# Earlier and denser start of the GCN layer inside the edge-counting loop: four early block sums, a new block order, and a one-trip-per-group x preparation schedule

A Trainium2 kernel in raw Bass, reviewed for correctness before it was run.

## The reference

~~~python
import numpy as np
import jax
import jax.numpy as jnp
def _softmax(x, axis=-1):
    return jax.nn.softmax(x, axis=axis)
def _gelu(x):
    return jax.nn.gelu(x, approximate=True)
def _silu(x):
    return jax.nn.silu(x)
def _sigmoid(x):
    return jax.nn.sigmoid(x)
def _layernorm(x, axis=-1, eps=1e-05):
    m = jnp.mean(x, axis=axis, keepdims=True)
    v = jnp.var(x, axis=axis, keepdims=True)
    return (x - m) / jnp.sqrt(v + eps)
def _scatter_add(tgt, idx, src, axis=0):
    return tgt.at[idx].add(src)
def _segment_sum(src, seg, n):
    return jax.ops.segment_sum(src, seg, n)
kernel_name = 'mk_gnn_resnorm_d2_gnn_r32_d59480'
def setup_inputs(seed: int=0):
    np.random.seed(seed)
    _w = jnp.asarray
    def _rec_inputs():
        import jax
        import jax.numpy as jnp
        _gk = jax.random.key(seed)
        x = -0.000202 + 1 * jax.random.normal(jax.random.fold_in(_gk, 1), (3125, 128), jnp.float32)
        src = jax.random.randint(jax.random.fold_in(_gk, 2), (100000,), 0, 3125, jnp.int32)
        dst = jax.random.randint(jax.random.fold_in(_gk, 3), (100000,), 0, 3125, jnp.int32)
        _o = jnp.argsort(dst, stable=True)
        src = src[_o]
        dst = dst[_o]
        edge_type_8 = jax.random.randint(jax.random.fold_in(_gk, 12), (100000,), 0, 8, jnp.int32)
        return (x, src, dst, edge_type_8)
    x, src, dst, edge_type_8 = _rec_inputs()
    def _L0_gnn_setup():
        import jax, jax.numpy as jnp
        import numpy as np
        N = 50000
        E = 25000
        DIN, DH, DOUT, DCTX = (128, 128, 128, 64)
        def gcn_conv(x, src, dst, W, b):
            n = x.shape[0]
            h = x @ W
            loop = jnp.arange(n, dtype=src.dtype)
            s = jnp.concatenate([src, loop])
            d = jnp.concatenate([dst, loop])
            deg = jax.ops.segment_sum(jnp.ones(s.shape, h.dtype), d, num_segments=n)
            dinv = jax.lax.rsqrt(jnp.maximum(deg, 1.0))
            norm = dinv[s] * dinv[d]
            msgs = h[s] * norm[:, None]
            return jax.ops.segment_sum(msgs, d, num_segments=n) + b
        key = jax.random.key(seed)
        ks = jax.random.split(key, 8)
        x = jax.random.normal(ks[0], (N, DIN), jnp.float32)
        edge_index = jax.random.randint(ks[1], (2, E), 0, N, dtype=jnp.int64)
        ctx = jax.random.normal(ks[2], (1, DCTX), jnp.float32)
        init = lambda k, shp, fan: jax.random.normal(k, shp, jnp.float32) / np.sqrt(fan).astype(np.float32)
        W1 = init(ks[3], (DIN, DH), DIN)
        b1 = jnp.zeros((DH,), jnp.float32)
        W2 = init(ks[4], (DH, DOUT), DH)
        b2 = jnp.zeros((DOUT,), jnp.float32)
        Wg = init(ks[5], (DCTX, DOUT), DCTX)
        bg = jnp.zeros((DOUT,), jnp.float32)
        Wb = init(ks[6], (DCTX, DOUT), DCTX)
        return {'x': x, 'ctx': ctx, 'W1': W1, 'b1': b1, 'W2': W2, 'b2': b2, 'Wg': Wg, 'bg': bg, 'Wb': Wb, 'edge_index': edge_index}
    _L0_gnn_all = _L0_gnn_setup()
    _L0_gnn_in = {k: v for k, v in _L0_gnn_all.items() if k in ('ctx', 'W1', 'b1', 'W2', 'b2', 'Wg', 'bg', 'Wb')}
    del _L0_gnn_all
    def _L1_gnn_setup():
        import jax, jax.numpy as jnp
        import numpy as np
        N_ENT = 3125
        def _rgcn_layer(x, W, SW, b, src, dst, rel):
            xt = jnp.einsum('nd,rde->rne', x, W)
            msg = xt[rel, src]
            agg = jax.ops.segment_sum(msg, dst, num_segments=x.shape[0])
            return jax.nn.relu(agg + x @ SW + b)
        key = jax.random.key(seed)
        ks = jax.random.split(key, 8)
        d, R, E = (128, 8, 18750)
        scale = 1.0 / np.sqrt(d)
        return {'entity_emb': jax.random.normal(ks[0], (N_ENT, d), dtype=jnp.float32), 'w1': jax.random.normal(ks[1], (R, d, d), dtype=jnp.float32) * scale, 'sl1': jax.random.normal(ks[2], (d, d), dtype=jnp.float32) * scale, 'b1': jnp.zeros((d,), dtype=jnp.float32), 'w2': jax.random.normal(ks[3], (R, d, d), dtype=jnp.float32) * scale, 'sl2': jax.random.normal(ks[4], (d, d), dtype=jnp.float32) * scale, 'b2': jnp.zeros((d,), dtype=jnp.float32), 'edge_index': jax.random.randint(ks[5], (2, E), 0, N_ENT, dtype=jnp.int64), 'edge_type': jax.random.randint(ks[6], (E,), 0, R, dtype=jnp.int64)}
    _L1_gnn_all = _L1_gnn_setup()
    _L1_gnn_in = {k: v for k, v in _L1_gnn_all.items() if k in ('w1', 'sl1', 'b1', 'w2', 'sl2', 'b2')}
    del _L1_gnn_all
    return {'x': x, 'src': src, 'dst': dst, 'edge_type_8': edge_type_8, 'L0_gnn_ctx': _L0_gnn_in['ctx'], 'L0_gnn_W1': _L0_gnn_in['W1'], 'L0_gnn_b1': _L0_gnn_in['b1'], 'L0_gnn_W2': _L0_gnn_in['W2'], 'L0_gnn_b2': _L0_gnn_in['b2'], 'L0_gnn_Wg': _L0_gnn_in['Wg'], 'L0_gnn_bg': _L0_gnn_in['bg'], 'L0_gnn_Wb': _L0_gnn_in['Wb'], 'L1_gnn_w1': _L1_gnn_in['w1'], 'L1_gnn_sl1': _L1_gnn_in['sl1'], 'L1_gnn_b1': _L1_gnn_in['b1'], 'L1_gnn_w2': _L1_gnn_in['w2'], 'L1_gnn_sl2': _L1_gnn_in['sl2'], 'L1_gnn_b2': _L1_gnn_in['b2']}
def reference(x, src, dst, edge_type_8, L0_gnn_ctx, L0_gnn_W1, L0_gnn_b1, L0_gnn_W2, L0_gnn_b2, L0_gnn_Wg, L0_gnn_bg, L0_gnn_Wb, L1_gnn_w1, L1_gnn_sl1, L1_gnn_b1, L1_gnn_w2, L1_gnn_sl2, L1_gnn_b2):
    import jax
    import jax.numpy as jnp
    def _L0_gnn_ref(x, ctx, W1, b1, W2, b2, Wg, bg, Wb, edge_index):
        import jax, jax.numpy as jnp
        import numpy as np
        N = 50000
        E = 25000
        DIN, DH, DOUT, DCTX = (128, 128, 128, 64)
        def gcn_conv(x, src, dst, W, b):
            n = x.shape[0]
            h = x @ W
            loop = jnp.arange(n, dtype=src.dtype)
            s = jnp.concatenate([src, loop])
            d = jnp.concatenate([dst, loop])
            deg = jax.ops.segment_sum(jnp.ones(s.shape, h.dtype), d, num_segments=n)
            dinv = jax.lax.rsqrt(jnp.maximum(deg, 1.0))
            norm = dinv[s] * dinv[d]
            msgs = h[s] * norm[:, None]
            return jax.ops.segment_sum(msgs, d, num_segments=n) + b
        src, dst = (edge_index[0], edge_index[1])
        gate = jax.nn.sigmoid(ctx @ Wg + bg)
        bias = ctx @ Wb
        h = jax.nn.leaky_relu(gcn_conv(x, src, dst, W1, b1), negative_slope=0.2)
        out = gcn_conv(h, src, dst, W2, b2)
        return out * gate + bias
    def _L1_gnn_ref(entity_emb, w1, sl1, b1, w2, sl2, b2, edge_index, edge_type):
        import jax, jax.numpy as jnp
        import numpy as np
        N_ENT = 3125
        def _rgcn_layer(x, W, SW, b, src, dst, rel):
            xt = jnp.einsum('nd,rde->rne', x, W)
            msg = xt[rel, src]
            agg = jax.ops.segment_sum(msg, dst, num_segments=x.shape[0])
            return jax.nn.relu(agg + x @ SW + b)
        src, dst = (edge_index[0], edge_index[1])
        x = _rgcn_layer(entity_emb, w1, sl1, b1, src, dst, edge_type)
        x = _rgcn_layer(x, w2, sl2, b2, src, dst, edge_type)
        return x
    edge_index = jnp.stack([src, dst])
    x = _layernorm(x + _L0_gnn_ref(x, L0_gnn_ctx, L0_gnn_W1, L0_gnn_b1, L0_gnn_W2, L0_gnn_b2, L0_gnn_Wg, L0_gnn_bg, L0_gnn_Wb, edge_index), axis=-1)
    x = _layernorm(x + _L1_gnn_ref(x, L1_gnn_w1, L1_gnn_sl1, L1_gnn_b1, L1_gnn_w2, L1_gnn_sl2, L1_gnn_b2, edge_index, edge_type_8), axis=-1)
    return x
_drawn_inputs = setup_inputs
def setup_inputs(seed=0):
    import zlib
    import numpy as np
    out = dict(_drawn_inputs(seed))
    spreads = {'L0_gnn_b1': (0.0, 0.287),
     'L0_gnn_b2': (0.0, 0.1),
     'L0_gnn_bg': (0.0, 0.8),
     'L1_gnn_b1': (0.0, 0.708),
     'L1_gnn_b2': (0.0, 2.0)}
    factors = {'L0_gnn_W1': 8.0, 'L0_gnn_Wg': 3.507}
    for name, (base, spread) in spreads.items():
        noise = np.random.default_rng([zlib.crc32(name.encode()), seed]).standard_normal(out[name].shape)
        drawn = base * np.exp(spread * noise) if base else spread * noise
        out[name] = jnp.asarray(drawn.astype(out[name].dtype))
    for name, factor in factors.items():
        out[name] = (out[name] * factor).astype(out[name].dtype)
    return out
~~~

## The kernel before

This version passed the check below.

Parts that the change does not touch are left out, as marked.

~~~python
import concourse.bass as bass
from concourse import mybir
from contextlib import ExitStack
N_NODES, D, R, CTX = 3125, 128, 8, 64
E = 100000
P = 128
TILES = -(-N_NODES // P)
NP = TILES * P
LAST = N_NODES - (TILES - 1) * P
BATCH = 1024
CH = BATCH // P
NB = -(-E // BATCH)
TAIL = E - (NB - 1) * BATCH
FULL = 96
CHUNKS = -(-E // P)
W = 64
PASSES = NP // W
NO_NODE = 8191
LN_EPS = 1e-5
SLOPE = 0.2
BANK = 512
NBLK = -(-NP // BANK)
PARTS = 3
EARLY_SUMS = 3
BLOCK_ORDER = ((2, 3, 4, NBLK - 1, NBLK - 2, 0, 1), (1, 0, *range(2, NBLK)))
BLOCK_BUFFER = ((0, 1, 0, 0, 1, 0, 1), (1, 0, *(b % 2 + 1 - 2 * (b % 2) for b in range(2, NBLK))))
FEATURES_AFTER = {3: (0, 1), 4: (2, 3), 5: (4,), 6: (5,)}
PAIR = 2
GROUPS = -(-NP // (PAIR * P))
STRIPS = GROUPS * P
GKEYS = PAIR * TILES
CELLS = CH * GKEYS
UNITS = NP // (PAIR * CH)
UNIT_BLOCK = BANK // (PAIR * CH)
PAIRS = UNITS // 2
GROUP_PAIRS = P // (2 * CH)
HOT_RING = 2
PREP_SETS = ((0,), (1, 2), (3, 4, 5, 6), (7, 8, 9, 10, 11, 12))
FIRST_COLS = -(-CHUNKS // P)
EARLY = len(PREP_SETS[0]) * P
HALF = 32
HCOLS = HALF * R
RSTRIP = 2 * PAIR
HSTRIPS = HALF // RSTRIP
RKEYS = R * TILES
RCELLS = PAIR * RKEYS
USED, MADE = 36, 48
LAST_BLOCK = 256
RGROUPS = -(-MADE * HALF // (PAIR * P))
RSTRIPS = RGROUPS * P
PER_CHUNK = 4
BACK, WIN = 32, 64
GATHERS, ONEHOTS, HOTS, RINGS = 6, 4, 3, 4
AHEAD = 3
QUAD = 4 * HALF
STAGES3 = 4
STAGES = 8
TBANKS = 6
FAST_STAGES, FAST_BANKS = 6, 4
WIN_BANK = 6
DST, ROW, SRC, EDGE_ARRAYS = range(4)
EDGE_COLS = NB * CH
assert NB * BATCH >= E and NB % 2 == 0 and NP % W == 0 and CELLS <= BANK and RCELLS <= BANK
assert NBLK % 2 == 1 and UNITS % 2 == 0
assert USED % 4 == 0 and MADE % 4 == 0 and E // N_NODES * PER_CHUNK == P
assert tuple(g for s in PREP_SETS for g in s) == tuple(range(GROUPS))
assert E % P and PER_CHUNK * (CHUNKS - 1) - BACK + WIN >= N_NODES
def block_width(b):
    return min(BANK, NP - b * BANK)
class Gathers:
    def __init__(self, first_node):
# ... lines 72 to 80 left out
        for q, (a, b) in enumerate(self.blocks):
            for c in range(self.first, CHUNKS):
                base = PER_CHUNK * c - BACK
                if base + WIN > a and base < b:
                    batch = (c - self.first) // CH
                    slot = max(slot, batch)
# ... lines 87 to 93 left out
class Made:
    def __init__(self, slots):
        pairs, others = USED // 2, MADE - USED
        self.buffer, self.number, self.made, self.tenant, begin = [0, 1], [0, 1], [2], [None, None], []
        for w in range(pairs):
            begin.append(HSTRIPS * len(self.number))
            own, held = 2 * ((w + 1) % 2), w - 1 if w else None
            places = [own, own + 1]
            for n in range(others * w // pairs, others * (w + 1) // pairs):
                self.buffer.append(own)
                self.number.append(USED + n)
                self.tenant.append(held)
                places = [own + 1, own]
            if w + 1 < pairs:
                for place in places:
                    self.tenant.append(held if place not in self.buffer[begin[w] // HSTRIPS:] else None)
                    self.buffer.append(place)
                    self.number.append(2 * (w + 1) + place % 2)
                self.made.append(len(self.number))
        assert len(self.number) == MADE and sorted(self.number) == list(range(MADE))
        n, gap = TILES * PARTS, 2
        begin.append(max(HSTRIPS * MADE, begin[-1] + 2 * HSTRIPS))
        self.pieces = [[] for _ in range(begin[-1])]
        for w in range(pairs):
            own = begin[w + 1] - begin[w] - gap
            for i in range(own):
# ... lines 120 to 128 left out
def spread_sums(slots):
    n, pairs, sums = TILES * PARTS, MADE // 2, []
    for s in range(slots):
        a, b = (n + n * (pairs - 1) * min(t, slots - 3) // (slots - 3) for t in (s, s + 1))
        sums.append([(j, max(a - j * n, 0), min(b - j * n, n)) for j in range(pairs) if a < (j + 1) * n and b > j * n])
    quads = [next(s for s, r in enumerate(sums) if (2 * i + 1, n) in [(j, k) for j, _, k in r]) + 1 for i in range(MADE // 4)]
    return sums, quads
def tile_order(gathers, quad_slots):
# ... lines 137 to 140 left out
    for s in range(gathers.slots):
        if waiting and waiting[0][0] <= s:
            at[s] = waiting.pop(0)[1]
    return at, [t for _, t in waiting]
# ... lines 145 to 157 left out
def gnn_kernel(nc, x, src, dst, rel, ctx_in, W1, b1, W2, b2, Wg, bg, Wb, w1, sl1, rb1, w2, sl2, rb2, out):
    f32, i32, f16, bf16 = mybir.dt.float32, mybir.dt.int32, mybir.dt.float16, mybir.dt.bfloat16
    ALU, ACT, AX = mybir.AluOpType, mybir.ActivationFunctionType, mybir.AxisListType
    table_gcn = nc.dram_tensor("table_gcn", (NP, D), f32).ap()
    tables_rel = [nc.dram_tensor(f"table_rel{n}", (NP * R, D), f32).ap() for n in range(2)]
    rcounts_dram = nc.dram_tensor("rcounts", (MADE, P, TILES * HCOLS), f16).ap()
    counts_dram = [nc.dram_tensor(f"counts{b}", (P, TILES, block_width(b)), f16).ap() for b in range(NBLK)]
    with ExitStack() as stack:
        def sb(name, shape, dt=f32):
            return stack.enter_context(nc.sbuf_tensor(name, shape, dt))
        def sem(name):
            return stack.enter_context(nc.semaphore(name))
# ... lines 170 to 223 left out
        HALF_COLS = TILES * HCOLS
        hot_mem = sb("hot_mem", [P, HALF_COLS], f16)
        PAIR_COLS = 2 * CH * P
# ... lines 227 to 261 left out
        ps = stack.enter_context(nc.psum_tensor("ps", [P, 8, BANK], f32))
# ... lines 263 to 311 left out
        XG = -(-TILES // 4)
        EDGE_LOADS, W_LOADS = 9, 14
        CTX_BANK, DEG_BANK, KEY_BANK, COUNT_BANK, FAULT_BANK = 4, 4, 6, 7, 5
        TURN_BANK, SPREAD_BANK, FEAT_BANK = 4, 5, 6
        SUM_BANK, QUAD_BANK, ROW_BANK, GATHER_BANK = 4, 5, 6, 7
# ... lines 317 to 330 left out
        def node_tiles(b):
            return range(4 * b, min(4 * b + 4, TILES))
        sum_block = [b for order in BLOCK_ORDER for b in order]
        sum_buffer = [u for buffers in BLOCK_BUFFER for u in buffers]
        RESIDENT = (*range(EARLY_SUMS + 2), NBLK, NBLK + 1)
        loads_until = [len([j for j in range(i + 1) if sum_buffer[j] == sum_buffer[i] and j not in RESIDENT]) for i in range(2 * NBLK)]
        assert all(sum_buffer[i] == sum_block[i] % 2 for i in range(EARLY_SUMS + 2)) and NBLK == 7
        normed_until, fast_rows = [], []
        for b in BLOCK_ORDER[1]:
            fast_rows.append([(t, h) for t in node_tiles(b) for h in range(2)])
            normed_until.append(sum(len(rows) for rows in fast_rows) // 2)
        def buffer_of(i):
            return blocks[:, sum_buffer[i], 0:TILES * block_width(sum_block[i])]
        def rows_before(p):
            return sum(len(rows) for rows in fast_rows[:p])
        def block_pairs(b):
            return min(UNITS, (b + 1) * UNIT_BLOCK) // 2
        def for_batches(eng, body):
# ... lines 349 to 354 left out
        def blocks_stored(eng):
            for u in range(2):
                eng.wait_ge(counts_stored[u], 16 * len(range(u, NBLK, 2)))
        def fast_tables_stored(eng):
            for s in range(FAST_STAGES):
# ... lines 360 to 364 left out
        LOOP_BATCHES = NB * PASSES
        WINDOWS = 4
# ... lines 367 to 373 left out
        TAIL_BANKS = (2, 3, ROW_BANK, 1)
        LEAD_IN, LEAD_ON = 12, 18
        assert len(tiles_left) == 2 and slots2 - 1 not in tile_at
        first_batch = {2: 0, 3: slots2}
        first_block = {2: 0, 3: len(gathers[2].blocks)}
        PAIRS2 = USED // 2
        first_pair = {2: 0, 3: PAIRS2}
        first_quad = {2: 0, 3: USED // 4}
        rows_until, counted = [], [0] * GATHERS
        for layer in (2, 3):
            for n in range(gathers[layer].slots):
                u = (first_batch[layer] + n) % GATHERS
                counted[u] += 16 * gathers[layer].chunks(n)[1]
                rows_until.append(counted[u])
        finals = sorted([(s, 0, i, range(i, i + 1)) for i, s in enumerate(quads3)]
                        + [(s, -1, q, range(a // P, b // P)) for q, ((a, b), s) in enumerate(zip(gathers[3].blocks, gathers[3].end_slot))],
                        key=lambda e: (e[0], e[1]))
        def finals_of(s):
            return [f for f, e in enumerate(finals) if e[0] == s]
        key_events = [("strips", g) for g in range(GROUPS)] + [("relations", n) for n in range(RGROUPS // 3)]
        columns_until, n = [], 0
        for kind, g in key_events:
            n += 2 if kind == "strips" and g < RGROUPS else 1
            columns_until.append(n)
        STARTS_AT, KEYS_AT, RELS_AT, FAULTS_AT, FLAG_AT = {1: 0, 2: 2, 3: 8}, {1: 4, 2: 14, 3: 19}, 26, 21, 24
        KEYS_TURNED, RELS_TURNED = {1: 5, 2: 15, 3: 20}, 28
        GATE_AT, ROOTS_AT, DIAG_AT, TURN_AT = 20, 21, 30, 32
        def early_products(h):
            n, both = TILES * PARTS + 1, []
            for i in range(EARLY_SUMS):
                at, pairs = h - block_pairs(sum_block[i]) - 1, UNIT_BLOCK // 2
                if 0 <= at < pairs:
                    both += [(i, k) for k in range(n * at // pairs, n * (at + 1) // pairs)]
            return both
        def key_events_at(h):
            at = []
            for e, (kind, g) in enumerate(key_events):
                if kind == "relations":
                    when = RELS_TURNED + g
                else:
                    n = next(i for i, groups in enumerate(PREP_SETS) if g in groups)
                    when = KEYS_TURNED[n] + PREP_SETS[n].index(g) if n else 0
                if h == when:
                    at.append(e)
            return at
        assert KEYS_TURNED[3] + len(PREP_SETS[3]) <= RELS_TURNED and RELS_TURNED + RGROUPS // 3 <= TURN_AT and FLAG_AT < TURN_AT
        def strip_pair(k):
            return made.number[k // HSTRIPS] * (HALF // PAIR) + 2 * (k % HSTRIPS)
        def halves_done(s):
            return [j for j in range(MADE) if HSTRIPS * j + HSTRIPS - 1 in made.steps[s]]
        def sums_done(pieces):
            return [w for w, _, end in pieces if end == TILES * PARTS]
        def blocks_done(layer, s):
            return [q for q, end in enumerate(gathers[layer].end_slot) if end == s]
        def ends_batch(layer, q):
            s = gathers[layer].end_slot[q]
            i = max(i for i, entry in enumerate(gathers[layer].in_slot[s]) if entry[3] == q)
            return (s, i) in gathers[layer].batch_end.values()
        def quads_done(layer, s):
            return [i for i, end in enumerate(made.quad_slot if layer == 2 else quads3) if end == s]
        def row_stored(r, h):
            return stored3[(2 * r + h) % STAGES3], 16 * ((2 * r + h) // STAGES3)
        def parts_of(tiles):
            return [parts[:, c, tiles[0]:tiles[-1] + 1, :].rearrange("p t f -> p (t f)") for c in range(PARTS)]
        def split_block(n):
            return n % XG if n < XG else BLOCK_ORDER[n // XG - 1][n % XG]
        def split_features(n):
            b = split_block(n)
# ... lines 442 to 459 left out
        def _(sp):
# ... lines 461 to 474 left out
            for tile, dram in ((dst_i, dst), (src_i, src), (rel_i, rel)):
                sp.dma_start(tile[NB - 1:NB, 0:TAIL], dram[(NB - 1) * BATCH:E].rearrange("(b e) -> b e", b=1)).then_inc(edges_loaded, 16)
            sp.wait_ge(rows_loaded[0], 32 * len(PREP_SETS[0]))
            for tile, dram in ((wg1, W1), (wg2, W2), (ws1, sl1), (ws2, sl2), (wgate, Wg), (wbias, Wb)):
                sp.dma_start(tile[:, :], dram).then_inc(weights_loaded, 16)
# ... lines 480 to 486 left out
            sp.dma_start(xn[0:LAST, TILES - 1, :], x[(TILES - 1) * P:N_NODES, :]).then_inc(x_loaded, 16)
            for b in range(NBLK):
                sp.wait_ge(units_copied, block_pairs(b))
                sp.dma_start(counts_dram[b][:, :, :].rearrange("p t n -> p (t n)"),
                             blocks[:, b % 2, 0:TILES * block_width(b)]).then_inc(counts_stored[b % 2], 16)
            def load_block(i):
                sp.wait_ge(block_summed, max(j for j in range(i) if sum_buffer[j] == sum_buffer[i]) + 1)
                sp.dma_start(buffer_of(i), counts_dram[sum_block[i]][:, :, :].rearrange("p t n -> p (t n)"))\
                    .then_inc(counts_loaded[sum_buffer[i]], 16)
            def store_table(p):
# ... lines 497 to 509 left out
            def relational():
# ... lines 511 to 526 left out
                for s in range(slots3 + 2):
# ... lines 528 to 531 left out
                    for f in finals_of(s - 2):
                        store_final(f)
                sp.wait_ge(out_stored, 16 * sum(1 + (TILES - 1 in e[3] and len(e[3]) > 1) for e in finals))
            def store_final(f):
                tiles = finals[f][3]
# ... lines 537 to 571 left out
        def _(pool):
# ... lines 573 to 609 left out
            def rest_of(slow):
# ... lines 611 to 617 left out
                if not slow:
                    pool.wait_ge(edges_copied, CH)
                    for layer in (2, 3):
# ... lines 621 to 625 left out
                        for n in range(gathers[layer].slots):
                            m = first_batch[layer] + n
                            if m >= GATHERS:
                                pool.wait_ge(batch_done, m - GATHERS + 1)
                            if layer == 3 and n >= AHEAD:
                                pool.wait_ge(batch_done, m - AHEAD + 1)
                            pool.nop(nofuse=True)
                            first, chunks = gathers[layer].chunks(n)
                            for j in range(chunks):
                                if layer == 2 and j % 2 == 0 and n >= AHEAD and made.steps[n - AHEAD]:
                                    steps = made.steps[n - AHEAD]
                                    pool.wait_ge(rstrip_counted, min(steps[0] + len(steps) * j // chunks + 1, MADE * HSTRIPS))
# ... lines 638 to 666 left out
        def _(act):
            act.wait_ge(patterns_ready, 5)
            def copy_columns(e):
                kind, n = key_events[e]
                act.wait_ge(keys_turned, e + 1)
                if kind == "strips":
                    keys = ps[:, KEY_BANK, 0:2 * P].rearrange("p (a s) -> p a s", a=2)
                    nc.scalar.activation(hot_cols[:, :, n * P:(n + 1) * P], keys, ACT.Copy).then_inc(cols_copied, 1)
                    if n < RGROUPS:
                        nc.scalar.activation(rel_cols[:, 0, n * P:(n + 1) * P], keys[:, 0, :], ACT.Copy).then_inc(cols_copied, 1)
                else:
                    nc.scalar.activation(rel_cols[:, 1, n * 3 * P:(n + 1) * 3 * P], ps[:, KEY_BANK, 0:3 * P], ACT.Copy).then_inc(cols_copied, 1)
            def evacuate_units(h):
                b, at = 2 * h // UNIT_BLOCK, 2 * h % UNIT_BLOCK * PAIR * CH
                if b >= 2 and at == 0:
                    act.wait_ge(counts_stored[b % 2], 16 * (b // 2))
                    if b - 2 in BLOCK_ORDER[0][:EARLY_SUMS]:
                        act.wait_ge(block_summed, BLOCK_ORDER[0].index(b - 2) + 1)
                act.wait_ge(unit_counted, h + 1)
                nc.scalar.activation(block_of(b)[:, :, at:at + 2 * PAIR * CH].rearrange("p t (u n) -> p t u n", u=2),
                                     ps[:, 2 * (h % 2):2 * (h % 2) + 2, 0:CELLS].rearrange("p u (n t) -> p t u n", t=TILES), ACT.Copy)\
                    .then_inc(units_copied, 1)
            def copy_early(i):
                b = sum_block[i]
                act.wait_ge(block_summed, i + 1)
                nc.scalar.activation(acc[:, b * BANK:(b + 1) * BANK], ps[:, DEG_BANK + i % 2, 0:BANK], ACT.Copy).then_inc(early_copied, 1)
# ... lines 693 to 701 left out
                if n < 2 * XG:
                    act.wait_ge(feat_done, n + 1)
                else:
                    act.wait_ge(normed, normed_until[n % XG])
                nc.scalar.activation(split_parts(n)[0], split_features(n), ACT.Copy).then_inc(high_ready, 1)
            def mid_part(n):
                act.wait_ge(rest_ready, n + 1)
                nc.scalar.activation(split_parts(n)[1], split_rest(n), ACT.Copy).then_inc(mid_ready, 1)
            for h in range(PAIRS):
                for e in key_events_at(h):
                    copy_columns(e)
                if h == GATE_AT + 1:
                    act.wait_ge(gate_product, 1)
                    nc.scalar.activation(gate[:, :], ps[:, CTX_BANK, 0:1], ACT.Sigmoid, bias=cols[:, 2:3]).then_inc(gate_ready, 1)
                if h == ROOTS_AT:
                    act.wait_ge(degrees_ready, 1)
                    nc.scalar.activation(dinv_col[:, :, :], degrees[:, :, :], ACT.Sqrt, bias=ones[:, 0:1]).then_inc(degrees_sqrt, 1)
                for g in range(XG):
                    if h == TURN_AT + 1 + 2 * g:
                        copy_x(g)
                        copy_dinv(g)
                    if h == TURN_AT + 4 + 2 * g:
                        high_part(g)
                    if h == TURN_AT + 6 + 2 * g:
                        mid_part(g)
                for i in range(EARLY_SUMS):
                    if h == block_pairs(sum_block[i]) + 1 + UNIT_BLOCK // 2:
                        copy_early(i)
                if h:
                    evacuate_units(h - 1)
            evacuate_units(PAIRS - 1)
            def rest_of(slow):
                plan = products(slow)
                if slow:
                    act.wait_ge(deg_ready, 1)
                    nc.scalar.activation(dinv[:, :], dinv[:, :], ACT.Sqrt).then_inc(deg_sqrt, 1)
                    blocks_stored(act)
                def deviation(p):
                    b = BLOCK_ORDER[1][p]
                    tiles = slice(node_tiles(b)[0], node_tiles(b)[-1] + 1)
                    act.wait_ge(var_ready, p + 1)
                    nc.scalar.activation(std[:, tiles], mv[:, tiles, 1], ACT.Sqrt, bias=eps[:, 0:1]).then_inc(std_ready, 1)
# ... lines 744 to 782 left out
                def turn_counts(k):
                    j, q = k // HSTRIPS, k % HSTRIPS
                    if q == 0 and made.stores(j):
                        act.wait_ge(halves_stored[made.buffer[j]], 16 * made.stores(j))
                        if made.tenant[j] is not None:
# ... lines 788 to 886 left out
        def _(pe):
# ... lines 888 to 894 left out
            def turn_keys(e):
# ... lines 896 to 898 left out
                if kind == "strips":
                    pe.wait_ge(keys_ready, 1 + next(i for i, groups in enumerate(PREP_SETS) if n in groups))
                    for a, rows in enumerate((src_rows, first_keys if n in PREP_SETS[0] else dst_rows)):
                        last = nc.tensor.transpose(ps[:, KEY_BANK, a * P:(a + 1) * P], rows[:, n, :], ident[:, :])
                else:
# ... lines 904 to 907 left out
            pe.wait_ge(ident_ready, 1)
            count_firsts(0, PREP_SETS[0], KEY_BANK)
            count_firsts(1, [g for groups in PREP_SETS[1:] for g in groups], COUNT_BANK)
            def count_pair(h):
                if h >= 2:
# ... lines 913 to 953 left out
            def early_product(i, k):
                b = sum_block[i]
                n, total = block_width(b), ps[:, DEG_BANK + i % 2, 0:block_width(b)]
                if k == 0:
                    pe.wait_ge(units_copied, block_pairs(b))
                    if i >= 2:
                        pe.wait_ge(early_copied, i - 1)
                if k == TILES * PARTS:
                    nc.tensor.matmul(total, layer_self[0][:, :], tin[:, b * BANK:b * BANK + n], start=False, stop=True).then_inc(block_summed, 1)
                    return
                t, c = k // PARTS, k % PARTS
                if i == 0 and t % 4 == 0 and c == 0:
                    pe.wait_ge(low_ready, t // 4 + 1)
                nc.tensor.matmul(total, parts[:, c, t, :], buffer_of(i)[:, t * n:(t + 1) * n], start=(k == 0), stop=False)
            for h in range(PAIRS):
                for e in key_events_at(h):
                    turn_keys(e)
                if h == GATE_AT:
                    find_gate()
                if h == FLAG_AT:
                    sum_faults()
                for g in range(XG):
                    if h == TURN_AT + 2 * g:
                        turn_x(g)
                        spread_dinv(g)
                    if h == TURN_AT + 3 + 2 * g:
                        pe.wait_ge(scaled, g + 1)
                        if g >= 2:
                            pe.wait_ge(rest_ready, g - 1)
                        find_features(g)
                count_pair(h)
                for i, k in early_products(h):
                    early_product(i, k)
            pe.wait_ge(units_copied, PAIRS)
            pe.wait_ge(low_ready, XG)
            def rest_of(slow):
                plan = products(slow)
                def turn_edges(c, bank):
                    arrays = EDGE_ARRAYS if slow else EDGE_ARRAYS - 1
                    for a in range(arrays):
                        last = nc.tensor.transpose(ps[:, bank, a * NB:(a + 1) * NB], edge_f[:, a, c * P:(c + 1) * P], ident[0:NB, 0:NB])
                    last.then_inc(edges_turned, 1)
                def window(u, left):
                    for j in range(CH):
# ... lines 998 to 1019 left out
                def sum_counts(i):
                    layer, b = i // NBLK, sum_block[i]
                    n = block_width(b)
                    total = ps[:, DEG_BANK + i % 2, 0:n]
                    if i < EARLY_SUMS + 2:
                        pe.wait_ge(early_copied, i - 1)
                    else:
# ... lines 1027 to 1029 left out
                    first = True
                    for s, own in enumerate(BLOCK_ORDER[0]):
                        if i == NBLK:
                            if s == 3:
                                second_features(XG - 1)
# ... lines 1035 to 1047 left out
                def turn_group_y(p):
                    if p < 2:
                        pe.wait_ge(edges_copied, CH)
                    else:
                        pe.wait_ge(xT_copied, p - 1)
                    pe.wait_ge(block_read, NBLK + p + 1)
                    turn_y(BLOCK_ORDER[1][p], WIN_BANK + p % 2)
                def turn_group_back(p):
                    pe.wait_ge(normed, normed_until[p])
                    for t in node_tiles(BLOCK_ORDER[1][p]):
                        last = nc.tensor.transpose(ps[:, WIN_BANK + p % 2, (t % 4) * P:(t % 4 + 1) * P], xn[:, t, :], ident[:, :])
                    last.then_inc(xn_turned, 1)
                def find_table(p):
                    pe.wait_ge(xT_copied, p + 1)
                    for q, (t, h) in enumerate(fast_rows[p], rows_before(p)):
                        if q >= FAST_BANKS:
                            pe.wait_ge(*evacuated(q - FAST_BANKS))
                        nc.tensor.matmul(ps[:, q % FAST_BANKS, :], xT[:, t * P:(t + 1) * P],
                                         wr1[:, 4 * h:4 * h + 4, :].rearrange("p r f -> p (r f)"), start=True, stop=True).then_inc(product_done, 1)
                def gcn_layers():
                    for i in range(EARLY_SUMS, NBLK):
                        sum_counts(i)
                        for s in FEATURES_AFTER[i]:
                            second_features(s)
                        if i - EARLY_SUMS < CH // 2:
                            for c in (2 * (i - EARLY_SUMS), 2 * (i - EARLY_SUMS) + 1):
                                if c >= 2:
                                    pe.wait_ge(edges_copied, c - 1)
                                turn_edges(c, WIN_BANK + c % 2)
                    for s in range(XG + 3):
                        if s < XG:
                            sum_counts(NBLK + s)
                        if 1 <= s <= XG:
                            turn_group_y(s - 1)
                        if 2 <= s <= XG + 1:
                            turn_group_back(s - 2)
                        if s >= 3:
                            find_table(s - 3)
                if slow:
                    pe.wait_ge(x_copied, XG)
                    pe.wait_ge(edges_ready, 1)
                    for c in range(CH):
                        turn_edges(c, c)
                    pe.wait_ge(edges_copied, CH)
# ... lines 1092 to 1121 left out
                def sum_product(layer, u, k):
# ... lines 1123 to 1140 left out
                    if layer == 3:
                        if u == 0 and c == 0:
                            pe.wait_ge(tile_low, t + 1)
                        t = row_order[t]
# ... lines 1145 to 1149 left out
                def add_message(layer, s, i):
# ... lines 1151 to 1163 left out
                    base = PER_CHUNK * c - BACK
                    ends_block = s == own.end_slot[q] and not any(block_ == q for _, _, _, block_ in own.in_slot[s][i + 1:])
                    last = nc.tensor.matmul(ps[:, GATHER_BANK, a - start_:b - start_], got[m % GATHERS][:, j, :],
                                            nodehot[:, m % ONEHOTS, j, a - base:b - base], start=False, stop=ends_block)
# ... lines 1168 to 1284 left out
        def _(dve):
# ... lines 1286 to 1322 left out
            def make_keys(n):
# ... lines 1324 to 1337 left out
                if groups[0] < RGROUPS:
                    some = slice(groups[0], min(groups[-1] + 1, RGROUPS))
                    nc.vector.scalar_tensor_tensor(out=rel_bases[:, some, :], in0=dst_rows[:, some, :], scalar=float(RKEYS),
                                                   in1=high[:, 0:some.stop - some.start, :], op0=ALU.mult, op1=ALU.add)
# ... lines 1342 to 1348 left out
            def make_rel_keys():
                dve.wait_ge(rels_loaded, 16 * RGROUPS)
                nc.vector.scalar_tensor_tensor(out=rel_rows[:, :, :], in0=rel_rows[:, :, :].bitcast(i32), scalar=float(TILES),
                                               in1=rel_bases[:, :, :], op0=ALU.mult, op1=ALU.add).then_inc(rel_keys_ready, 1)
# ... lines 1353 to 1355 left out
            find_before(0, EARLY)
            find_bases(0, PREP_SETS[0], KEY_BANK)
            find_before(EARLY, STRIPS)
            find_starts(0)
            find_bases(1, [g for groups in PREP_SETS[1:] for g in groups], COUNT_BANK)
            dve.wait_ge(patterns_ready, 5)
            def check_edges():
# ... lines 1363 to 1383 left out
            def pair_hots(h):
# ... lines 1385 to 1387 left out
                if h % GROUP_PAIRS == 0:
                    dve.wait_ge(cols_copied, columns_until[key_events.index(("strips", h // GROUP_PAIRS))])
                for hot, n, a in ((low_hot, P, 0), (cell_hot, GKEYS, 1)):
                    keys = hot_cols[:, a, first:first + 2 * CH].rearrange("p (s e) -> p s e", e=2)
# ... lines 1392 to 1422 left out
            for h in range(PAIRS):
                for n in range(1, len(PREP_SETS)):
                    if h == STARTS_AT[n]:
                        find_starts(n)
                    if h == KEYS_AT[n]:
                        make_keys(n)
                if h == KEYS_AT[3] + 1:
                    dve.sem_inc(degrees_ready, 1)
                if h == RELS_AT:
                    make_rel_keys()
                if h == FAULTS_AT:
                    find_faults()
                if h == GATE_AT + 2:
                    dve.wait_ge(gate_ready, 1)
                    nc.vector.scalar_tensor_tensor(out=shift[:, :], in0=cols[:, 1:2], scalar=gate[:, 0:1], in1=ps[:, CTX_BANK, 1:2],
                                                   op0=ALU.mult, op1=ALU.add).then_inc(shift_ready, 1)
                if h == ROOTS_AT + 2:
                    dve.wait_ge(degrees_sqrt, 1)
                    then(nc.vector.reciprocal(dinv_col[:, :, :], dinv_col[:, :, :]))
                if h == FLAG_AT + 1:
                    find_flag()
                for g in range(XG):
                    if h == DIAG_AT + 2 * g:
                        make_diag(g)
                    if h == TURN_AT + 2 + 2 * g:
                        scale_x(g)
                    if h == TURN_AT + 5 + 2 * g:
                        rest_part_of(g)
                    if h == TURN_AT + 7 + 2 * g:
                        low_part_of(g)
                pair_hots(h)
            dve.wait_ge(mode_ready, 1)
            steps_before = steps[0]
            def rest_of(slow):
                steps[0] = steps_before
                plan = products(slow)
                def copy_edges(c, bank):
                    dve.wait_ge(edges_turned, c + 1)
                    if slow:
                        nc.vector.tensor_copy(edges[:, :, :, c], ps[:, bank, 0:EDGE_ARRAYS * NB].rearrange("p (a b) -> p a b", a=EDGE_ARRAYS))\
                            .then_inc(edges_copied, 1)
                    else:
                        nc.vector.tensor_tensor(edges[:, DST, :, c], ps[:, bank, 0:NB],
                                                chunk_base.rearrange("p (b c) -> p b c", c=CH)[:, :, c], ALU.subtract)
                        nc.vector.tensor_copy(edges[:, ROW, :, c].bitcast(i32), ps[:, bank, NB:2 * NB]).then_inc(edges_copied, 1)
                def make_onehot(batch, u, base):
                    nc.vector.tensor_tensor(
# ... lines 1470 to 1503 left out
                def norm_group(p):
                    own, bank = node_tiles(BLOCK_ORDER[1][p]), WIN_BANK + p % 2
                    tiles = slice(own[0], own[-1] + 1)
                    dve.wait_ge(y_turned, p + 1)
# ... lines 1508 to 1518 left out
                def copy_group_back(p):
                    b = BLOCK_ORDER[1][p]
                    at = slice(b * BANK, b * BANK + block_width(b))
                    dve.wait_ge(xn_turned, p + 1)
# ... lines 1523 to 1530 left out
                def end_sum(i):
                    layer, n = i // NBLK, block_width(sum_block[i])
                    cut = slice(sum_block[i] * BANK, sum_block[i] * BANK + n)
                    dve.wait_ge(block_summed, i + 1)
                    (second_layer_end if layer else first_layer_end)(ps[:, DEG_BANK + i % 2, 0:n], cut).then_inc(block_read, 1)
                def end_early(i):
                    cut = slice(sum_block[i] * BANK, (sum_block[i] + 1) * BANK)
                    dve.wait_ge(early_copied, i + 1)
                    first_layer_end(acc[:, cut], cut).then_inc(block_read, 1)
                def gcn_layers():
                    dve.wait_ge(base_ready, 1)
                    for i in range(EARLY_SUMS):
                        end_early(i)
                    for i in range(EARLY_SUMS, NBLK + 1):
                        if i < NBLK:
                            end_sum(i)
                        features = FEATURES_AFTER[i] if i < NBLK else (XG - 1,)
                        rest_part_of(XG + features[0])
                        if i - EARLY_SUMS < CH // 2:
                            for c in (2 * (i - EARLY_SUMS), 2 * (i - EARLY_SUMS) + 1):
                                copy_edges(c, WIN_BANK + c % 2)
                        low_part_of(XG + features[0])
                        for s in features[1:]:
                            rest_part_of(XG + s)
                            low_part_of(XG + s)
                    for s in range(XG + 3):
                        if s < XG:
                            end_sum(NBLK + s)
                        if s == XG:
                            norm_group(s - 1)
                        if s >= 3:
                            copy_table(s - 3)
                        if 1 <= s < XG:
                            norm_group(s - 1)
                        if 2 <= s <= XG + 1:
                            copy_group_back(s - 2)
                            rest_part_of(2 * XG + s - 2)
                            low_part_of(2 * XG + s - 2)
# ... lines 1569 to 1736 left out
_INS = ['x', 'src', 'dst', 'edge_type_8', 'L0_gnn_ctx', 'L0_gnn_W1', 'L0_gnn_b1', 'L0_gnn_W2', 'L0_gnn_b2', 'L0_gnn_Wg',
        'L0_gnn_bg', 'L0_gnn_Wb', 'L1_gnn_w1', 'L1_gnn_sl1', 'L1_gnn_b1', 'L1_gnn_w2', 'L1_gnn_sl2', 'L1_gnn_b2']
def kernel(**inputs):
# ... lines 1740 to 1745 left out
    for name in _INS:
        a = _np.ascontiguousarray(inputs[name])
        arrays[f"in_{name}"] = a
        args[name] = nc.dram_tensor(f"in_{name}", a.shape, _mybir.dt.from_np(a.dtype), kind="ExternalInput").ap()
    out = nc.dram_tensor("out_0", (N_NODES, D), _mybir.dt.float32, kind="ExternalOutput").ap()
# ... lines 1751 to 1754 left out
~~~

## The change

The change hides more of the first GCN layer under the counting of edges. The x preparation chain (diagonals, transposes, scaling, features, three-way split) now runs one block per trip instead of one per two trips, with the diagonals starting at trip 26 and the transposes at trip 27. That lets block 1 be summed during the loop too, so four of the seven block sums finish early. The block order and buffers are rearranged so that only block 0 has to be reloaded before the second layer, and the edge transposes are spread over the three remaining sums.

~~~diff
--- before.py
+++ after.py
@@ -20,12 +20,13 @@
 SLOPE = 0.2
 BANK = 512
 NBLK = -(-NP // BANK)
 PARTS = 3
-EARLY_SUMS = 3
-BLOCK_ORDER = ((2, 3, 4, NBLK - 1, NBLK - 2, 0, 1), (1, 0, *range(2, NBLK)))
-BLOCK_BUFFER = ((0, 1, 0, 0, 1, 0, 1), (1, 0, *(b % 2 + 1 - 2 * (b % 2) for b in range(2, NBLK))))
-FEATURES_AFTER = {3: (0, 1), 4: (2, 3), 5: (4,), 6: (5,)}
+EARLY_SUMS = 4
+BLOCK_ORDER = ((1, 2, 3, 4, NBLK - 1, NBLK - 2, 0), (0, NBLK - 2, *range(1, NBLK - 2), NBLK - 1))
+BLOCK_BUFFER = ((1, 0, 1, 0, 0, 1, 0), (0, 1, 0, 1, 0, 1, 0))
+FEATURES_AFTER = {4: (0, 1), 5: (2, 3, 4), 6: (5,)}
+EDGES_AFTER = {4: (0, 1, 2), 5: (3, 4, 5), 6: (6, 7)}
 PAIR = 2
 GROUPS = -(-NP // (PAIR * P))
 STRIPS = GROUPS * P
 GKEYS = PAIR * TILES
@@ -394,30 +395,33 @@
         columns_until, n = [], 0
         for kind, g in key_events:
             n += 2 if kind == "strips" and g < RGROUPS else 1
             columns_until.append(n)
-        STARTS_AT, KEYS_AT, RELS_AT, FAULTS_AT, FLAG_AT = {1: 0, 2: 2, 3: 8}, {1: 4, 2: 14, 3: 19}, 26, 21, 24
-        KEYS_TURNED, RELS_TURNED = {1: 5, 2: 15, 3: 20}, 28
-        GATE_AT, ROOTS_AT, DIAG_AT, TURN_AT = 20, 21, 30, 32
+        STARTS_AT, KEYS_AT, RELS_AT, FAULTS_AT, FLAG_AT = {1: 0, 2: 2, 3: 8}, {1: 4, 2: 14, 3: 22}, 25, 23, 24
+        KEYS_TURNED, RELS_TURNED = {1: 5, 2: 15, 3: 23}, 26
+        GATE_AT, ROOTS_AT, DIAG_AT, TURN_AT = 20, 23, 26, 27
+        LOW_AT = TURN_AT + 7
         def early_products(h):
             n, both = TILES * PARTS + 1, []
             for i in range(EARLY_SUMS):
                 at, pairs = h - block_pairs(sum_block[i]) - 1, UNIT_BLOCK // 2
+                if i == 0:
+                    at, pairs = h - LOW_AT, block_pairs(sum_block[0]) + 1 + pairs - LOW_AT
                 if 0 <= at < pairs:
                     both += [(i, k) for k in range(n * at // pairs, n * (at + 1) // pairs)]
             return both
         def key_events_at(h):
             at = []
             for e, (kind, g) in enumerate(key_events):
                 if kind == "relations":
-                    when = RELS_TURNED + g
+                    when = RELS_TURNED
                 else:
                     n = next(i for i, groups in enumerate(PREP_SETS) if g in groups)
-                    when = KEYS_TURNED[n] + PREP_SETS[n].index(g) if n else 0
+                    when = KEYS_TURNED[n] + PREP_SETS[n].index(g) // (2 if n == 3 else 1) if n else 0
                 if h == when:
                     at.append(e)
             return at
-        assert KEYS_TURNED[3] + len(PREP_SETS[3]) <= RELS_TURNED and RELS_TURNED + RGROUPS // 3 <= TURN_AT and FLAG_AT < TURN_AT
+        assert KEYS_TURNED[3] + len(PREP_SETS[3]) // 2 <= RELS_TURNED < TURN_AT and FLAG_AT < TURN_AT
         def strip_pair(k):
             return made.number[k // HSTRIPS] * (HALF // PAIR) + 2 * (k % HSTRIPS)
         def halves_done(s):
             return [j for j in range(MADE) if HSTRIPS * j + HSTRIPS - 1 in made.steps[s]]
@@ -716,14 +720,14 @@
                 if h == ROOTS_AT:
                     act.wait_ge(degrees_ready, 1)
                     nc.scalar.activation(dinv_col[:, :, :], degrees[:, :, :], ACT.Sqrt, bias=ones[:, 0:1]).then_inc(degrees_sqrt, 1)
                 for g in range(XG):
-                    if h == TURN_AT + 1 + 2 * g:
+                    if h == TURN_AT + 1 + g:
                         copy_x(g)
                         copy_dinv(g)
-                    if h == TURN_AT + 4 + 2 * g:
+                    if h == TURN_AT + 4 + g:
                         high_part(g)
-                    if h == TURN_AT + 6 + 2 * g:
+                    if h == TURN_AT + 6 + g:
                         mid_part(g)
                 for i in range(EARLY_SUMS):
                     if h == block_pairs(sum_block[i]) + 1 + UNIT_BLOCK // 2:
                         copy_early(i)
@@ -972,12 +976,12 @@
                     find_gate()
                 if h == FLAG_AT:
                     sum_faults()
                 for g in range(XG):
-                    if h == TURN_AT + 2 * g:
+                    if h == TURN_AT + g:
                         turn_x(g)
                         spread_dinv(g)
-                    if h == TURN_AT + 3 + 2 * g:
+                    if h == TURN_AT + 3 + g:
                         pe.wait_ge(scaled, g + 1)
                         if g >= 2:
                             pe.wait_ge(rest_ready, g - 1)
                         find_features(g)
@@ -1068,10 +1072,10 @@
                     for i in range(EARLY_SUMS, NBLK):
                         sum_counts(i)
                         for s in FEATURES_AFTER[i]:
                             second_features(s)
-                        if i - EARLY_SUMS < CH // 2:
-                            for c in (2 * (i - EARLY_SUMS), 2 * (i - EARLY_SUMS) + 1):
+                        if i in EDGES_AFTER:
+                            for c in EDGES_AFTER[i]:
                                 if c >= 2:
                                     pe.wait_ge(edges_copied, c - 1)
                                 turn_edges(c, WIN_BANK + c % 2)
                     for s in range(XG + 3):
@@ -1441,15 +1445,15 @@
                     then(nc.vector.reciprocal(dinv_col[:, :, :], dinv_col[:, :, :]))
                 if h == FLAG_AT + 1:
                     find_flag()
                 for g in range(XG):
-                    if h == DIAG_AT + 2 * g:
+                    if h == DIAG_AT + g:
                         make_diag(g)
-                    if h == TURN_AT + 2 + 2 * g:
+                    if h == TURN_AT + 2 + g:
                         scale_x(g)
-                    if h == TURN_AT + 5 + 2 * g:
+                    if h == TURN_AT + 5 + g:
                         rest_part_of(g)
-                    if h == TURN_AT + 7 + 2 * g:
+                    if h == TURN_AT + 7 + g:
                         low_part_of(g)
                 pair_hots(h)
             dve.wait_ge(mode_ready, 1)
             steps_before = steps[0]
@@ -1545,10 +1549,10 @@
                         if i < NBLK:
                             end_sum(i)
                         features = FEATURES_AFTER[i] if i < NBLK else (XG - 1,)
                         rest_part_of(XG + features[0])
-                        if i - EARLY_SUMS < CH // 2:
-                            for c in (2 * (i - EARLY_SUMS), 2 * (i - EARLY_SUMS) + 1):
+                        if i in EDGES_AFTER:
+                            for c in EDGES_AFTER[i]:
                                 copy_edges(c, WIN_BANK + c % 2)
                         low_part_of(XG + features[0])
                         for s in features[1:]:
                             rest_part_of(XG + s)
~~~

## The check

The check is the build for the chip, then a run in the instruction-level simulator with its race detector on. The run must end, and the outputs must be finite and agree with the reference within bounds. The ways it can end:

A. it passes
B. a data race: two accesses to the same memory (SBUF, PSUM or DRAM) that nothing orders, a PSUM bank conflict among them
C. a semaphore race: a wait that different increments can meet, or an increment or clear that is not ordered with a wait and can change what the wait sees
D. deadlock or hang: instructions wait on each other for ever, whether the build finds the cycle, the simulator stops, or the run times out
E. NaN or inf turns up in an output or on the way
F. wrong values: finite, but they differ from the reference by more than the check allows
G. a read of memory that was never written or still holds another tile's data, or an access out of bounds
H. the build refuses the kernel: no space, an operand or instruction that the hardware rules do not allow, or a check of the builder such as low-precision accumulation
I. the chip stops the program with an error

## The review, before the run

Numbers used: TILES 25, NBLK = XG = 7, PAIRS 100, and `block_pairs` = 16, 32, 48, 64, 80, 96, 100.

**Count buffers: safe.** The early sums take blocks 1, 2, 3, 4 from buffers 1, 0, 1, 0.
- Sum 0 runs at trips 34..48: `pairs` = 32+1+16-34 = 15, and 76 products end exactly at trip 48. Sums 1, 2, 3 run at 49..64, 65..80 and 81..96.
- ACT overwrites buffer 1 with block 3 only after `block_summed` ≥ 1. Blocks 4, 5 and 6 wait for 2, 3 and 4.
- Only sum 6 (block 0, buffer 0) is loaded in layer one, after `block_summed` ≥ 5.
- Sums 7 (block 0) and 8 (block 5) find their blocks resident. The assert on `sum_buffer` holds for i = 0..5.

**Degree banks among the sums: safe.** Sum 2 waits for `early_copied` ≥ 1 and sum 3 for 2. Sums 4 and 5 wait for 3 and 4, and four copies are made, at ACT trips 49, 65, 81 and 97.

**Key transposes: safe.** Two events now share a trip. PE and ACT visit them in the same order, and ACT waits on `keys_turned`. The last read of bank 6 is at ACT trip 26, and `find_features(0)` follows at trip 30. The edited assert gives 26 <= 26 < 27.

**Edge transposes: safe.** `EDGES_AFTER` covers 0..7 on both engines. From c = 2, PE waits for `edges_copied` ≥ c-1. PE can issue three `second_features` without a cycle: the third, `second_features(4)`, waits for `block_read` ≥ 5 and `rest_ready` ≥ 8, and DVE gives both in the step before.

**Loop deadlock: none found.** `find_features(g)` at PE trip 30+g waits for `rest_part_of(g-2)` at DVE trip 30+g. That precedes `pair_hots`, and its own inputs come from earlier trips.

**Split and diagonal scratch: some doubt.** Previously `low_part_of(g)` preceded `rest_part_of(g+1)` on DVE, so one rest buffer would have sufficed. Now rest g+1 is at trip 33+g and low g at 34+g, which needs two. Similarly, `make_diag(g+2)` used to follow `scale_x(g)` and now precedes it by a trip. The buffer counts and waits are not shown.

**PSUM bank 4: the place that deserves the least trust.** `TURN_BANK` and `DEG_BANK` are both 4.
- PE's last `turn_x(6)` is at trip 33. ACT's `copy_x(6)` is at `h == TURN_AT + 1 + g` = 34.
- PE's `early_product(0, 0)` writes `ps[:, DEG_BANK + i % 2, 0:block_width(b)]`, which is bank 4, at `LOW_AT` = 34.

The waits in front of that matmul are these:
- `pe.wait_ge(units_copied, block_pairs(b))` asks for 32, which ACT reaches at its trip 32.
- `count_pair(34)` needs bank pair 0–1 freed by unit pair 32. That asks for 33, reached at the end of ACT trip 33, before `copy_x(6)`.
- `pe.wait_ge(low_ready, t // 4 + 1)` asks for 1. `low_part_of(0)` is the first preparation step DVE issues at trip 34 and depends on `mid_part(0)` at ACT trip 33.
- `find_features(4)` asks for `scaled` ≥ 5 and `rest_ready` ≥ 3. These lead back to `copy_x(4)` and `high_part(2)`.
- The hot matrices of trip 34 come after `scale_x(5)`, which leads only to `copy_x(5)` and `copy_dinv(5)`.

None of these covers `copy_x(6)`. ACT reaches it at trip 34 after `mid_part(1)` and `high_part(3)`, and `evacuate_units(33)` comes later still.

The ACT read of tile 24's columns and the PE write of 512 columns therefore hit one bank with no order between them. The Trainium skill's PSUM page says that two engines on the same bank and quadrant are not arbitrated and must be guarded by semaphore.

Before the change `copy_x(6)` was at trip 45. The first early product was at trip 49 behind `units_copied` ≥ 48, so the counter covered it. In time DVE is probably slow enough that ACT finishes first, but a detector that follows ordering would still report it.

Bank 5 is not exposed: `copy_dinv(6)` is at trip 34 and sum 1 starts at 49.

**Numerics: unchanged.** The same products are summed in another block order.

Chances: A 0.14, B 0.72, C 0.02, D 0.04, E 0.01, F 0.04, G 0.01, H 0.01, I 0.01.

Forecast: B

## The result

The version failed with a data race.

~~~text
PsumBankConflict: PSUM bank conflict (core 0): PE WRITE(ps) and the earlier Activation READ(ps) both use PSUM bank 4, partitions 0-31, and nothing orders them: the earlier instruction is Activation instruction #75 and engine PE is only synchronized with Activation instructions through #72. Two engines may not access one 2048-byte PSUM bank within the same 32-partition quadrant at the same time, reads included and whether or not their bytes overlap (here partitions 0-127 on Activation and 0-127 on PE): the bank is one single-ported RAM per partition and the hardware does not arbitrate. On trn2 the NEFF runs to completion and NRT reports TRAINIUM_NC_ERROR_TYPE_PSUM_COLLISION (NRT_EXEC_COMPLETED_WITH_ERR, code 1004), a colliding read can return corrupted data and a colliding Activation or DVE write is mostly dropped; measured for every pairing of a PE write, an Activation read or write and a DVE read or write in one block, clean across quadrants and across banks. Order the two with a semaphore wait, or put them on different banks. (neuron-cc's scheduler fences such pairs, in a pass concourse does not run; Tile serializes the accesses to each PSUM bank.)
Prior Instruction I-4970 : ACT Activation wait:S[x_turned]>=7 out=[dt.float32@xT_set+3072:[[3200, 128], [1, 128]]] in=[dt.float32@ps_set+2048:[[4096, 128], [1, 128]], 0, 1, 0] func=ActivationFunctionType.Copy  update:S[x_copied]++1
Current Instruction I-7791 :  PE Matmult wait:S[low_ready]>=1 out=[dt.float32@ps_set+2048:[[4096, 128], [1, 512]]] in=[dt.float16@blocks_set+12800:[[25600, 128], [1, 512]], dt.bfloat16@raw_set:[[16384, 128], [1, 128]]] start_tensor_calc=True stop_tensor_calc=False tile_size=(128, 128) tile_position=(0, 0) 
~~~

## The repair

A later version passed the same check. Against the failing version:

~~~diff
--- before.py
+++ after.py
@@ -956,18 +956,20 @@
                                             tin[:, t * P:(t + 1) * P], layer_w[layer][:, :], start=True, stop=True)
                 last.then_inc(feat_done, 1)
             def early_product(i, k):
                 b = sum_block[i]
                 n, total = block_width(b), ps[:, DEG_BANK + i % 2, 0:block_width(b)]
                 if k == 0:
                     pe.wait_ge(units_copied, block_pairs(b))
                     if i >= 2:
                         pe.wait_ge(early_copied, i - 1)
+                    else:
+                        pe.wait_ge(dinv_copied if i else x_copied, XG)
                 if k == TILES * PARTS:
                     nc.tensor.matmul(total, layer_self[0][:, :], tin[:, b * BANK:b * BANK + n], start=False, stop=True).then_inc(block_summed, 1)
                     return
                 t, c = k // PARTS, k % PARTS
                 if i == 0 and t % 4 == 0 and c == 0:
                     pe.wait_ge(low_ready, t // 4 + 1)
                 nc.tensor.matmul(total, parts[:, c, t, :], buffer_of(i)[:, t * n:(t + 1) * n], start=(k == 0), stop=False)
             for h in range(PAIRS):
                 for e in key_events_at(h):
~~~

## Why

**The fault.** `DEG_BANK` and `TURN_BANK` are the same PSUM bank: `CTX_BANK, DEG_BANK, KEY_BANK, COUNT_BANK, FAULT_BANK = 4, 4, 6, 7, 5` and `TURN_BANK, SPREAD_BANK, FEAT_BANK = 4, 5, 6`. The turned x tiles and the even block sums therefore both live in bank 4. The change moves the last use of the first and the first use of the second into the same trip.

- With `TURN_AT` = 27, PE's `turn_x(6)` is at trip 33. ACT's `copy_x(6)`, at `h == TURN_AT + 1 + g`, is at trip 34.
- With `LOW_AT = TURN_AT + 7`, PE's `early_product(0, 0)` is also at trip 34.

The tool's message names this pair. The ACT instruction waits for `x_turned` >= 7 and reads 128 columns at `ps_set+2048`, which is element 4 × 512, the start of bank 4. It writes at `xT_set+3072`, which is 24 × 128, so it handles tile 24, the only tile of group 6. The PE instruction is a starting matmul of 512 columns at the same address. It waits for `low_ready` >= 1, so it is the product with i = 0 and k = 0.

**Why nothing ordered them.** `pe.wait_ge(units_copied, block_pairs(b))` asks for 32, since `sum_block[0]` is now 1. ACT reaches 32 with `evacuate_units(31)`, at trip 32. `low_ready` >= 1 goes back through `low_part_of(0)` to `mid_part(0)`, at ACT trip 33.

At trip 34 ACT issues `mid_part(1)`, `high_part(3)` and then `copy_x(6)`. The last step of trip 33 is `evacuate_units(32)`. If each step is one numbered instruction, `copy_x(6)` at #75 makes `evacuate_units(32)` #72. That is exactly how far the tool says PE is synchronized.

**Why the old version passed.** `copy_x(6)` was at trip 33 + 12 = 45. Sum 0 was block 2 and started at trip 49 behind `units_copied` >= 48. ACT makes the 48th increment at trip 48, after `copy_x(6)`. The counter of unrelated copies covered the bank only because of the schedule.

**The repair.** For i = 0 the new line `pe.wait_ge(dinv_copied if i else x_copied, XG)` makes PE wait for `x_copied` >= 7 before the sum's first write to bank 4. The tool's print of `copy_x(6)` ends in `update:S[x_copied]++1`, so the wait rests on the completion of the very read that was in conflict. This cures the race; it does not merely quiet the check.

It adds no cycle. `copy_x(6)` needs PE's work of trip 33. The ACT steps before it at trip 34 need `rest_ready` >= 2, from DVE trip 33, and `feat_done` >= 4, from `find_features(3)` at PE trip 33.

The `dinv_copied` half, for i = 1, has nothing to do with the reported conflict. Sum 1 starts at trip 49 behind `units_copied` >= 48, while `copy_dinv(6)` is at ACT trip 34, so that order already held through the counter. It states the bank 5 dependency directly. A repair with only the `x_copied` wait was not run.

**Not settled.** The message calls the ACT read the earlier one, but it does not say whether the two accesses overlapped in time. Whether tile 24's features would ever have come out wrong is not shown.

## On a chip

Yes, it can do harm: the Trainium skill's PSUM page says the hardware neither arbitrates nor stalls when two engines use one bank and quadrant at once, so the run ends with status 1004, and a colliding read can return wrong data, here tile 24 of the turned x. If PE ran ahead of the ACT copy altogether, the copy would read a partial block sum instead, which follows from the code. Whether the two would meet in time on a chip was not run.

## The review in hindsight

The forecast was B, and the review named the bank and both accesses the tool reported. The deciding step was to notice that `TURN_BANK` and `DEG_BANK` are both 4, and then to follow every wait in front of `early_product(0, 0)` back to the last ACT step it covers. It found that all of them stop before `copy_x(6)` at ACT trip 34.

It also compared the old schedule, in which `units_copied` >= 48 covered trip 45 by position. That showed why a wait that had been enough no longer was.

The value of 33 for `count_pair(34)` rests on lines that are left out, and the tool's "#72" agrees with it. Its doubt about the rest and diagonal scratch is closed by the repaired version, which changes none of that code and passed. Its finding that bank 5 is not exposed still holds by the count, although the repair adds a wait there too. No real flaw shows.

## What to carry to other kernels

When a schedule is compressed or work is started earlier, list every name that maps to the same PSUM bank and find the last reader of the old use and the first writer of the new one. Then check that some wait in front of that writer covers that reader's own completion. A counter of other work on the reader's engine orders the two only while its threshold falls after the reader in that engine's program order, so recompute it whenever trip numbers or thresholds move. A wait on the reader's own semaphore, as in the repair, does not take that order from trip numbers; after a move, check still that its count includes the reader and that nothing the reader needs stands behind the wait.
